# A change to a kernel

A Trainium2 kernel in raw Bass. Each change is traced through the code before it is run; then its result is given, and at the end why.

## The inputs

From the reference program:

~~~python
kernel_name = 'mk_vit_tower_d1_tok_img768_r4_0978e2'
~~~

The reference program's inputs, by name, type and shape:

~~~text
x: float32 [64, 3, 224, 224]
L0_tok_W: float32 [192, 768]
L0_tok_b: float32 [192]
L0_tok_class_token: float32 [1, 192]
L0_tok_pos_embed: float32 [197, 192]
L0_attn_w_qkv: float32 [192, 576]
L0_attn_w_proj: float32 [192, 192]
L0_attn_b_proj: float32 [192]
L0_ffn_router_w: float32 [8, 192]
L0_ffn_w1: float32 [8, 192, 768]
L0_ffn_b1: float32 [8, 768]
L0_ffn_w2: float32 [8, 768, 192]
L0_ffn_b2: float32 [8, 192]
~~~

## The kernel

This version passes the check below. Parts that the changes do not touch are left out, as marked.

~~~python
from contextlib import ExitStack
import numpy as np
import concourse.bass as bass
from concourse import mybir
F32 = mybir.dt.float32
F16 = mybir.dt.float16
BF16 = mybir.dt.bfloat16
U16 = mybir.dt.uint16
U32 = mybir.dt.uint32
I32 = mybir.dt.int32
ALU = mybir.AluOpType
ACT = mybir.ActivationFunctionType
AX = mybir.AxisListType
IMGS, CHANS, SIDE, NPATCH = 64, 3, 224, 14
PATCH = SIDE // NPATCH
SEQ = NPATCH * NPATCH + 1
D = 192
DIN = CHANS * PATCH * PATCH
KIN = DIN // 128
HEADS, DH = 12, 16
REACH = 6
TOKENS = IMGS * SEQ
WINDOWS, QUERIES, KEYS = 8, 30, 42
TRIO, QUADS = 3, 4
VKEYS, VCOLS = TRIO * KEYS, HEADS * (DH + 1)
SPAN = WINDOWS * QUERIES
ROWS = SPAN // 2
BLOCKS = -(-TOKENS // SPAN)
GROUPS = -(-BLOCKS // 2)
KEY_WIDTH = SPAN + 2 * REACH
H_RING, QK_RING, RING = 6, 3, 4
TAB_PARTS, TAB_ROWS = 110, 440
assert QUERIES + 2 * REACH == KEYS and TRIO * QUADS == HEADS and TAB_ROWS >= SEQ - 1 + SPAN
EXPERTS, FF = 8, 768
MF = FF // 128
WS = 64.0
EPS = 1e-5
MASKED = -1e30
CHOSEN = 2
NUMBER_AT = 2 * D
WEIGHT_AT = NUMBER_AT + 2
PAYLOAD = WEIGHT_AT + 2 * EXPERTS
BATCH = 384
PARTS = BATCH // 128
UPS = 4
REGION = TOKENS + BATCH
SPARE = EXPERTS * REGION
BATCHES = (CHOSEN * TOKENS + EXPERTS * (BATCH - 1)) // BATCH
HEAD = 11
EARLY_GROUP, EARLY_AT = 20, 51
EARLY_BLOCKS = 2 * (EARLY_GROUP + 1)
TWO_FROM, WIDE_FROM = 4, 9
LATE = BATCHES - HEAD
EARLY_STEPS, TABLE_STEPS = 23, 42
# ... lines 55 to 57 left out
THIRD_UP, THIRD_SHIFT = 171, 9
assert PARTS == 3 and all(n * THIRD_UP >> THIRD_SHIFT == n // 3 for n in range((TOKENS + BATCH) // 128 + 1))
STEPS, COUNTS_READ = 26, 13
PART_AT = (0, 5, 11, COUNTS_READ, STEPS)
STACK = [list(range(128)), list(range(128, 192)) + list(range(64)), list(range(64, 192))]
PRODUCTS = [(0, 0, 0), (1, 1, 0), (2, 2, 0), (0, 0, 1), (1, 1, 1)]
def need(eng, sem, value):
    if not isinstance(value, int) or value > 0:
        eng.wait_ge(sem, value)
def need_apart(eng, sem, value, met):
    eng.wait_ge(*met)
    eng.wait_ge(sem, value)
def pipeline(eng, body):
    for t in range(BLOCKS + 9):
        body(t)
def runs(t, behind):
    return behind <= t < BLOCKS + behind
def tile_rows(block, n):
    return max(0, min(ROWS, TOKENS - SPAN * block - ROWS * n))
def groups(t, behind):
    return (t - behind) // 2, (t - behind) % 2 == 0 and runs(t, behind)
PIECES = 3
PIECE_AT = [4, 5, 6, *range(9, BLOCKS, 2)][:PIECES * EXPERTS]
assert len(PIECE_AT) == PIECES * EXPERTS
def expert_piece(t):
    n = PIECE_AT.index(t) if t in PIECE_AT else None
    return (None, None) if n is None else divmod(n, PIECES)
def batch_pipeline(eng, body):
    with eng.Fori(0, (BATCHES - 2 - HEAD) // 4) as p:
        for k in range(HEAD, HEAD + 4):
            body(4 * p + k, k % 4, p + k // 4)
    for u in range(BATCHES - 2, BATCHES):
        body(u, u % 4, u // 4)
def vit_tower(nc, xt, w_embed, bias_tab, pos, w_qk, w_v, w_p, b_p, router, w1, b1, w2, b2,
              ident, band, above, numbers, token_no, fill, region_at, base_at, out):
    sorted_dram = nc.dram_tensor("sorted_scratch", (SPARE + BATCH, PAYLOAD), U16).ap()
    v_handle = nc.dram_tensor("v_scratch", (BLOCKS * SPAN + 2 * REACH, VCOLS), F32)
    v_dram = v_handle.ap()
    tab_dram = nc.dram_tensor("tab_scratch", (TAB_ROWS, D), F32).ap()
    with ExitStack() as ctx:
        def sb(name, shape, dt):
            return ctx.enter_context(nc.sbuf_tensor(name, shape, dt))
        def pb(name, shape, dt):
            return ctx.enter_context(nc.psum_tensor(name, shape, dt))
        def sem(name):
            return ctx.enter_context(nc.semaphore(name))
# ... lines 104 to 124 left out
        weights32["wr"] = sb("wr32", [128, 3, EXPERTS], F32)[:]
        wqk_both = sb("wqk_both", [128, 5 * D], F32)
        v_side = sb("v_side", [128, 5 * D // 2 + 3 * SPAN // 2 + 2 * VCOLS], F32)
        def three_two(both, cols):
            halves = both.bitcast(F16)
            return [halves[:, 0:3 * cols].rearrange("p (a c) -> p a c", a=3), halves[:, 3 * cols:].rearrange("p (a c) -> p a c", a=2)]
# ... lines 131 to 133 left out
        wqk, wv, wp, wr = weights16.values()
# ... lines 135 to 140 left out
        h1 = [sb(f"h1_{k}", [ROWS, 2, D], F32) for k in range(H_RING)]
        st1 = sb("st1", [ROWS, 2, 6], F32)
        mv1 = sb("mv1", [ROWS, 2, 2], F32)
        rs1 = sb("rs1", [ROWS, 2], F32)
        norm_side = sb("norm_side", [128, 4 * D], F32)
        xn1 = norm_side[0:ROWS, 0:2 * D].rearrange("p (n c) -> p n c", n=2)
# ... lines 147 to 163 left out
        def as_halves(space, m):
            return space.bitcast(F16).rearrange("p (m q) -> p m q", m=m)
# ... lines 166 to 189 left out
        xT2 = sb("xT2", [128, 2, 3, ROWS], F16)
# ... lines 191 to 195 left out
        logit = sb("logit", T8, F32)
# ... lines 197 to 203 left out
        near = pb("near", [128, 512], F32)
        token_bank = pb("token_bank", [128, 512], F32)
        far = pb("far", [128, 512], F32)
# ... lines 207 to 226 left out
        SENT, ADDED = 16 * 2 * CHOSEN, 16 * PARTS
        KDMA, VDMA = 16 * HEADS, 16 * TRIO
        def key_halves(h, block):
            chunk, at = (1, DH * h) if h < 8 else (2, 64 + DH * (h - 8))
            to = DH * (h % 8)
            return k_diag[to:to + DH, h], qk16[block % QK_RING][at:at + DH, chunk]
        def bank_of(u, m):
            if isinstance(u, int) and u < WIDE_FROM:
                return up[m % 2 if u >= TWO_FROM else 0]
            return up[m]
        def expert_of(eng, u):
            at = batch_expert[0:1, u:u + 1] if isinstance(u, int) else batch_expert[0:1, bass.ds(u, 1)]
            return eng.value_load(at, min_val=0, max_val=EXPERTS - 1)
        def last(u, back=0):
            return isinstance(u, int) and u >= BATCHES - 1 - back
        def nth_load(block):
            return 16 * (block // 2 + 1)
        block = ctx.enter_context(nc.Block())
        @block.sync
        def _(sp):
# ... lines 247 to 257 left out
            def load_tab(block):
                sp.dma_start(tab[block % 2][:], tab_dram[SPAN * block % SEQ:SPAN * block % SEQ + SPAN, :].rearrange("(n p) c -> p n c", n=2))\
                  .then_inc(s_tab[block % 2], 16)
            def load_band(block):
                sp.dma_start(band16[block % 2][:].rearrange("p n c -> p (n c)"), band[block]).then_inc(s_band[block % 2], 16)
# ... lines 263 to 273 left out
            def load(u, k):
                row = sp.value_load(batch_row[0:1, u:u + 1] if isinstance(u, int) else batch_row[0:1, bass.ds(u, 1)], min_val=0, max_val=SPARE)
                sp.dma_start(xT[k], sorted_dram[bass.ds(row, BATCH), 0:NUMBER_AT].bitcast(F16), transpose=True).then_inc(s_xT[k], 16)
                sp.dma_start(rows[k][:], sorted_dram[bass.ds(row, BATCH), NUMBER_AT:PAYLOAD].rearrange("(r p) c -> p r c", r=PARTS))\
                  .then_inc(s_rows[k], 16)
                sp.dma_start(bias2[k], b2[bass.ds(expert_of(sp, u), 1), :, :].rearrange("a p d -> (a p) d")).then_inc(s_rows[k], 16)
            def load_behind(u, k):
                need(sp, s["up_done"], MF * (u - 1))
                need(sp, s["meta_set"], u - 1)
                need(sp, s["biased"], u - 1)
                load(u + 2, (k + 2) % 4)
            def body(t):
                g, a = t - 2, t - 4
                if runs(t, 4):
# ... lines 288 to 290 left out
                    need(sp, s["scored"], 2 * a)
                    for h in range(8 if a < BLOCKS - 3 else HEADS):
                        sp.dma_start(*key_halves(h, a)).then_inc(s["k_diag_set"], 16)
                if runs(t, 3):
                    load_band(t - 3)
                if t == BLOCKS:
                    sp.wait_ge(s["table_step"], EARLY_STEPS)
                    for r in range(RING):
                        sp.wait_ge(s_sent[r], SENT * len(range(r, EARLY_BLOCKS, RING)))
                    sp.wait_ge(s["h1_set"], BLOCKS)
                    load(0, 0)
                if runs(t, 0) and t > 0:
                    need(sp, s["embedded"], t - 1)
                    sp.dma_start(patches[t % 2][:], xt[t]).then_inc(s_patch[t % 2], 16)
                    need(sp, s["h1_set"], t - 1)
                    load_tab(t)
                if runs(t, 2):
# ... lines 308 to 342 left out
            for e in range(EXPERTS):
                at = sp.value_load(end_i[0:1, e:e + 1], min_val=e * REGION, max_val=e * REGION + TOKENS)
                sp.dma_start(sorted_dram[bass.ds(at, BATCH), :].rearrange("(p r) c -> p r c", r=PARTS), fill_rows)\
                  .then_inc(s["filled"], 16)
            load_behind(WIDE_FROM - 1, (WIDE_FROM - 1) % 4)
# ... lines 348 to 353 left out
            def late(u, k, p):
                if not last(u, 1):
                    load_behind(u, k)
            batch_pipeline(sp, late)
        @block.gpsimd
        def _(pool):
# ... lines 360 to 369 left out
            pool.memset(v_diag[:], 0.0)
            pool.memset(v_rows[:], WS)
            pool.memset(k_diag[:], 0.0).then_inc(s["zero_mem"], 1)
            pool.memset(carrier[:], 0.0).then_inc(s["memory"], 1)
            def add_rows(u, k, p):
                pool.wait_ge(s["y_set"], u + 1)
                need(pool, s_added[1 - k % 2], ADDED * (2 * p + (k + 1) // 2))
                need(pool, s["carried"], u)
                if isinstance(u, int) and u == 0:
                    pool.wait_ge(s["memory"], 1)
                pool.tensor_tensor(carrier[:, 1:2], carrier[:, 0:1], carrier[:, 0:1], ALU.mult).then_inc(s["carried"], 1)
                for n in range(PARTS):
                    pool.indirect_dma_start(out=out, out_offset=bass.IndirectOffsetOnAxis(ap=token[k][:, n:n + 1], axis=0),
                                            in_=y[k % 2][:, n, :], in_offset=None, compute_op=ALU.add).then_inc(s_added[k % 2], 16)
            def rsqrt(mv, rs, number, n_th):
                pool.wait_ge(s["aggr" + number], n_th)
                pool.tensor_tensor(mv[:, :, 1], mv[:, :, 1], eps[0:ROWS, :], ALU.add).then_inc(s["var" + number], 1)
                pool.wait_ge(s["var" + number], n_th)
                need(pool, s["normed" + number], n_th - 1)
                pool.tensor_tensor(rs[:], mv[:, :, 1], half_pow[0:ROWS, :], ALU.pow).then_inc(s["rstd" + number], 1)
            def scatter(block, n):
                ring, rows = block // 2 % (RING // 2), tile_rows(block, n)
                for j in range(CHOSEN):
                    at = place[ring][0:rows, 2 * (block % 2) + n, j:j + 1]
                    pool.indirect_dma_start(out=sorted_dram, out_offset=bass.IndirectOffsetOnAxis(ap=at, axis=0),
                                            in_=payload[0:rows, 2 * (block % RING) + n, :], in_offset=None).then_inc(s_sent[block % RING], 16)
            def body(t):
# ... lines 397 to 399 left out
                if runs(t, 6):
                    pool.wait_ge(s["hi2"], b + 1)
                    at = 2 * (b % RING)
                    dst = payload[:, at:at + 2, :].bitcast(F16)
                    pool.tensor_tensor(dst[:, :, D:2 * D], xn2[:], dst[:, :, 0:D], ALU.subtract).then_inc(s["lo2"], 1)
                if t > BLOCKS + 1:
# ... lines 406 to 413 left out
                if runs(t, 0):
                    rsqrt(mv1, rs1, "1", f + 1)
                if t <= BLOCKS and runs(t, 9):
                    scatter(t - 9, 1)
                if runs(t, 0):
                    pool.wait_ge(s["hi1"], f + 1)
                    need(pool, s["turned1"], f)
                    pool.tensor_tensor(xs1[:, :, D:], xn1[:], xs1[:, :, 0:D], ALU.subtract).then_inc(s["lo1"], 1)
                if t < BLOCKS and runs(t, 5):
                    rsqrt(mv2, rs2, "2", d + 1)
# ... lines 424 to 438 left out
        def _(act):
# ... lines 440 to 443 left out
            for name, w in weights32.items():
                act.mul(weights16[name][0][:], w, WS).then_inc(s["weights"], 1)
            act.wait_ge(s["setup1"], 32)
            for row in (0, 32):
                act.mul(bp[row:row + 1, :], bp32[row:row + 1, :], WS).then_inc(s["weights"], 1)
            def pieces(bank):
                return bank[:].bitcast(F16)[:, 0:6 * ROWS].rearrange("p (n c r) -> p n c r", n=2, c=3)
            def gelu(u, k, m):
                if m == 0:
                    if isinstance(u, int) and u == 0:
                        act.wait_ge(s["table_step"], EARLY_STEPS)
                    act.wait_ge(s["meta_set"], u + 1)
                act.wait_ge(s["up_done"], MF * u + m + 1)
                need(act, s["lo_done"], MF // 2 * (u - 1) + m // 2 + 1)
                act.activation(act_out[:, m, :], bank_of(u, m), ACT.Gelu, bias=bias[k % 2][:, m:m + 1], scale=1.0 / WS).then_inc(s["gelu_done"], 1)
            def body(t):
                f, g, a, c, d, b = t, t - 1, t - 3, t - 4, t - 5, t - 6
                v = t - BLOCKS
                def early(*chunks):
                    for m in chunks:
                        if v >= 0:
                            gelu(v, v % 4, m)
# ... lines 466 to 480 left out
                def exponentials():
                    act.wait_ge(s["shifted"], 2 * (c + 1))
                    act.activation(flat, flat, ACT.Exp, scale=DH ** -0.5 / (WS * WS)).then_inc(s["exp_set"], 1)
                def high_routed():
                    act.wait_ge(s["normed2"], b + 1)
                    need(act, s_sent[b % RING], SENT * (b // RING))
                    at = 2 * (b % RING)
                    act.copy(payload[:, at:at + 2, 0:D].bitcast(F16), xn2[:]).then_inc(s["hi2"], 1)
                grp, due = groups(t, 8)
                def second_share():
                    act.wait_ge(s["step"], STEPS * grp + PART_AT[1] + 2)
                    act.activation(ratio[:], second[:], ACT.Exp).then_inc(s["weighed"], 1)
                def features():
                    act.wait_ge(s["turned1"], g + 1)
                    need(act, s["v_done"], g)
                    act.copy(xT1.rearrange("p c (n r) -> p n c r", n=2), pieces(token_bank)).then_inc(s["xT_set"], 1)
                def attended():
                    act.wait_ge(s["o_turned"], d + 1)
                    need(act, s["proj_done"], d)
                    act.copy(oT[:].rearrange("p c (x q) -> p c x q", q=QUERIES),
                             far[:].bitcast(F16)[:, 0:6 * 128].rearrange("p (c x r) -> p c x r", c=3, r=32)[:, :, :, 0:QUERIES]).then_inc(s["oT_set"], 1)
                def routed_features():
                    act.wait_ge(s["turned2"], b + 1)
                    need(act, s["routed"], b)
                    act.copy(xT2[:].rearrange("p n c r -> p (n c r)"), token_bank[:].bitcast(F16)[:, 0:6 * ROWS]).then_inc(s["xT2_set"], 1)
                def probabilities():
                    need(act, s["pv_done"], c)
                    for n in range(2):
                        act.wait_ge(s["prob_turned"], 2 * c + n + 1)
                        act.copy(pT[:, n].rearrange("p m q -> p (m q)"), scores[0:VKEYS, n, :]).then_inc(s["p_set"], 1)
                if v < 0:
# ... lines 512 to 523 left out
                    if runs(t, 4):
                        probabilities()
                else:
                    if runs(t, 1):
                        features()
                    if runs(t, 5):
                        attended()
                    early(1)
                    if runs(t, 4):
                        exponentials()
                    if due:
                        second_share()
                    if runs(t, 6):
                        high_routed()
                    early(2)
                    if runs(t, 4):
                        probabilities()
                    if runs(t, 6):
                        routed_features()
                    early(3)
                if runs(t, 6):
                    act.wait_ge(s["routed"], b + 1)
                    if b % 2 == 0:
                        need(act, s["marks_set"], b // 2)
                    at = 2 * (b % 2)
                    act.mul(logit[:, at:at + 2, :], far[0:ROWS, 0:2 * EXPERTS].rearrange("p (n e) -> p n e", n=2), 1.0 / WS)\
                       .then_inc(s["logit_set"], 1)
                if runs(t, 1):
                    act.wait_ge(s["qk_done"], g + 1)
                    need(act, s["scored"], 2 * (g - 2))
                    act.copy(qk16[g % QK_RING][:, :, 0, REACH:REACH + SPAN], qk[:, 0:3, 0:SPAN]).then_inc(s["qk_hi_set"], 1)
                    act.wait_ge(s["v_done"], g + 1)
                    need(act, s["v_out"], 16 * g)
                    if t == 1:
                        act.wait_ge(s["zero_mem"], 2)
                    act.copy(v_rows[:, :, :, 0:DH], token_bank[0:ROWS, 0:2 * D].rearrange("p (n x e) -> p n x e", n=2, e=DH)).then_inc(s["v_set"], 1)
                early(4, 5)
                if runs(t, 0):
                    act.wait_ge(s["normed1"], f + 1)
                    need(act, s["turned1"], f)
                    act.copy(xs1[:, :, 0:D], xn1[:]).then_inc(s["hi1"], 1)
                if runs(t, 5):
                    act.wait_ge(s["h2_set"], d + 1)
                    at = SPAN * d
                    if d < BLOCKS - 1:
                        act.dma_start(out[at:at + SPAN, :].rearrange("(n p) c -> p n c", n=2), h2[:]).then_inc(s["h2_out"], 16)
                    else:
                        for n in range(2):
                            rows = tile_rows(d, n)
                            act.dma_start(out[at + ROWS * n:at + ROWS * n + rows, :], h2[0:rows, n, :]).then_inc(s["h2_out"], 16)
                if piece == 0:
                    act.wait_ge(s["staged"], 32 * (e + 1))
                    act.mul(w1s[0][:, e, 0, :], stage1[:, 0, :], WS).then_inc(s["split_hi"], 1)
                if piece == 1:
                    act.mul(w1s[0][:, e, 1:3, :], stage1[:, 1:3, :], WS).then_inc(s["split_hi"], 1)
                if piece == 2:
                    act.mul(w2s[0][:, e], stage2[:], WS).then_inc(s["split_hi"], 1)
                if runs(t, 4):
                    act.wait_ge(s["norm_done"], c + 1)
# ... lines 583 to 588 left out
            def late(u, k, p):
                if not last(u):
                    for m in range(MF):
                        gelu(u + 1, k + 1, m)
# ... lines 593 to 595 left out
        def _(dve):
            dve.wait_ge(s["rows_in"], 32)
            dve.tensor_tensor(bias_rows, bias_rows, pos_rows, ALU.add).then_inc(s["tab_set"], 1)
            def statistics(h, st, mv, number, n_th):
                need(dve, s["rstd" + number], n_th - 1)
                for n in range(2):
                    ins = dve.bn_stats(st[:, n, :], h[:, n, :])
                ins.then_inc(s["stats" + number], 1)
                need_apart(dve, s["stats" + number], n_th, (s["rows_in"], 32))
                for n in range(2):
                    ins = dve.bn_aggr(mv[:, n, :], st[:, n, :])
                ins.then_inc(s["aggr" + number], 1)
            def normalise(h, mv, rs, xn, number, n_th):
                dve.wait_ge(s["rstd" + number], n_th)
                need(dve, s["lo" + number], n_th - 1)
                for n in range(2):
                    ins = dve.tensor_scalar(xn[:, n, :], h[:, n, :], mv[:, n, 0:1], rs[:, n:n + 1], ALU.subtract, ALU.mult)
                ins.then_inc(s["normed" + number], 1)
            def over_experts(x):
                return x[:].unsqueeze(2).to_broadcast(T8)
            def route_steps(grp, part):
                gk, ring, tiles = grp % 2, grp % (RING // 2), 2 * min(2, BLOCKS - 2 * grp)
                count = [PART_AT[part]]
                def then(ins):
                    count[0] += 1
                    ins.then_inc(s["step"], 1)
                    dve.wait_ge(s["step"], STEPS * grp + count[0])
                def choose(j):
                    then(dve.tensor_reduce(best[:], tmp[:], AX.X, ALU.max))
                    then(dve.tensor_tensor(chosen[j][:], tmp[:], over_experts(best), ALU.is_equal))
                ranks = rank[:].unsqueeze(1).to_broadcast(T8)
                if part == 0:
                    dve.wait_ge(s["logit_set"], min(2 * grp + 2, BLOCKS))
                    then(dve.tensor_reduce(top[:], logit[:], AX.X, ALU.max))
                    then(dve.tensor_tensor(logit[:], logit[:], over_experts(top), ALU.subtract))
                    then(dve.scalar_tensor_tensor(out=tmp[:], in0=logit[:], scalar=0.0, in1=ranks, op0=ALU.is_ge, op1=ALU.mult))
                    choose(0)
                if part == 1:
                    then(dve.scalar_tensor_tensor(out=logit[:], in0=chosen[0][:], scalar=MASKED, in1=logit[:], op0=ALU.mult, op1=ALU.add))
                    then(dve.tensor_reduce(second[:], logit[:], AX.X, ALU.max))
                    then(dve.tensor_tensor(tmp[:], logit[:], over_experts(second), ALU.is_ge))
                    then(dve.tensor_tensor(tmp[:], tmp[:], ranks, ALU.mult))
                    choose(1)
                    dve.tensor_tensor(marks[:], chosen[0][:], chosen[1][:], ALU.add).then_inc(s["marks_set"], 1)
                if part == 2:
                    dve.wait_ge(s["counted"], grp + 1)
                    old, new = region_end[gk], region_end[1 - gk]
                    then(dve.tensor_tensor(tmp[:], counts[:, 0:4, :], old[0:ROWS, :].unsqueeze(1).to_broadcast(T8), ALU.add))
                    then(dve.tensor_tensor(new[0:ROWS, :], counts[:, 4, :], old[0:ROWS, :], ALU.add))
                if part == 3:
                    for j in range(CHOSEN):
                        then(dve.tensor_tensor(scaled[j][:], chosen[j][:], tmp[:], ALU.mult))
                        then(dve.tensor_reduce(place_f[:, :, j], scaled[j][:], AX.X, ALU.add))
                    then(dve.tensor_scalar(place[ring][:, 0:tiles], place_f[:, 0:tiles], 0.0, None, ALU.add))
                    dve.wait_ge(s["weighed"], grp + 1)
                    then(dve.tensor_scalar(best[:], ratio[:], 1.0, None, ALU.add))
                    then(dve.reciprocal(best[:], best[:]))
                    then(dve.tensor_tensor(ratio[:], ratio[:], best[:], ALU.mult))
                    for j, share in enumerate((best, ratio)):
                        then(dve.scalar_tensor_tensor(out=scaled[j][:], in0=chosen[j][:], scalar=1.0, in1=over_experts(share),
                                                      op0=ALU.mult, op1=ALU.mult))
                    mine = payload[:, 4 * ring:4 * ring + tiles, :]
                    then(dve.tensor_tensor(mine[:, :, WEIGHT_AT:PAYLOAD].bitcast(F32), scaled[0][:, 0:tiles], scaled[1][:, 0:tiles], ALU.add))
                    then(dve.tensor_scalar(mine[:, :, NUMBER_AT:WEIGHT_AT].bitcast(U32).rearrange("p n c -> p (n c)"), token_at[:, 0:tiles], 0.0, None, ALU.add))
                    then(dve.tensor_scalar(token_at[:], token_at[:], 2.0 * SPAN, None, ALU.add))
                assert count[0] == PART_AT[part + 1], count[0]
            steps = [0]
            def then(ins):
                steps[0] += 1
                ins.then_inc(s["table_step"], 1)
                dve.wait_ge(s["table_step"], steps[0])
            def table_parts(space, slots):
                sizes = [slots * (EXPERTS + 1), slots] + [2 * EXPERTS] * 4 + [EXPERTS + 2] * 2 + [EXPERTS] * 2
                at = [sum(sizes[:n]) for n in range(len(sizes) + 1)]
                return [space[:, i:j] for i, j in zip(at, at[1:])], space[:, at[2]:at[8]]
            def count_batches(space, ends, rounding, starts, slots):
                (_, _, *prefix, _, _, count, count_i), cleared = table_parts(space, slots)
                count_i = count_i.bitcast(I32)
                then(dve.memset(cleared, 0.0))
                then(dve.tensor_tensor(count, ends, starts[:, 0:EXPERTS], ALU.subtract))
                then(dve.tensor_scalar(count_i, count, float(rounding), None, ALU.add))
                then(dve.tensor_scalar(count_i, count_i, 7, None, ALU.logical_shift_right))
                then(dve.tensor_scalar(count_i, count_i, float(THIRD_UP), None, ALU.mult))
                then(dve.tensor_scalar(count_i, count_i, THIRD_SHIFT, None, ALU.logical_shift_right))
                then(dve.tensor_copy(prefix[0][:, EXPERTS:], count_i))
                for n in range(3):
                    then(dve.tensor_tensor(prefix[n + 1][:, EXPERTS:], prefix[n][:, EXPERTS:], prefix[n][:, EXPERTS - 2 ** n:2 * EXPERTS - 2 ** n], ALU.add))
            def list_batches(space, starts, first_slot, slots):
                MAP = [1, slots, EXPERTS + 1]
# ... lines 685 to 699 left out
            def count_early():
                dve.wait_ge(s["numbers_in"], 32)
                count_batches(table_space[0], region_end[(EARLY_GROUP + 1) % 2][0:1, :], 0, base[0], HEAD)
            def list_early():
                begins, full, taken = list_batches(table_space[0], base[0], 0, HEAD)
                taken = taken[:, 0:EXPERTS + 1]
                then(dve.tensor_scalar(taken[:, 0:EXPERTS], begins[:, 0:EXPERTS], -1.0, float(HEAD), ALU.mult, ALU.add))
                then(dve.scalar_tensor_tensor(out=taken[:, 0:EXPERTS], in0=taken[:, 0:EXPERTS], scalar=0.0, in1=full, op0=ALU.max, op1=ALU.min))
                then(dve.memset(taken[:, EXPERTS:], 0.0))
                then(dve.scalar_tensor_tensor(out=base[1], in0=taken, scalar=float(BATCH), in1=base[0], op0=ALU.mult, op1=ALU.add))
                assert steps[0] == EARLY_STEPS, steps[0]
            def meta(u, k, p):
                e = expert_of(dve, u)
                dve.wait_ge(s_rows[k], 32 * (p + 1))
                need(dve, s["gelu_done"], MF * (u - 1))
                dve.tensor_scalar(bias[k % 2][:], b1s[:, bass.ds(e, 1), :].rearrange("p a m -> p (a m)"), 0.0, None, ALU.add)
                dve.tensor_scalar(weight[k][:], rows[k][:, :, WEIGHT_AT - NUMBER_AT:].bitcast(F32)[:, :, bass.ds(e, 1)].rearrange("p n a -> p (n a)"),
                                  0.0, None, ALU.add)
                dve.tensor_copy(token[k][:], rows[k][:, :, 0:WEIGHT_AT - NUMBER_AT].bitcast(U32).rearrange("p n a -> p (n a)"))\
                   .then_inc(s["meta_set"], 1)
            def split(u, k, j):
                m = slice(2 * j, 2 * j + 2)
                dve.wait_ge(s["gelu_done"], MF * u + 2 * j + 2)
                need(dve, s["down_done"], u - 1)
                dve.tensor_copy(g_hi[k % 2][:, m, :], act_out[:, m, :]).then_inc(s["hi_done"], 1)
                dve.wait_ge(s["hi_done"], MF // 2 * u + j + 1)
                dve.tensor_tensor(g_lo[k % 2][:, m, :], act_out[:, m, :], g_hi[k % 2][:, m, :], ALU.subtract).then_inc(s["lo_done"], 1)
            WIDE = [128, PARTS, D]
            def add_bias(u, k):
                dve.wait_ge(s["down_done"], u + 1)
                dve.scalar_tensor_tensor(out=y[k % 2], in0=down, scalar=1.0 / WS, in1=bias2[k].unsqueeze(1).to_broadcast(WIDE), op0=ALU.mult, op1=ALU.add)\
                   .then_inc(s["biased"], 1)
            def weigh(u, k):
                dve.wait_ge(s["biased"], u + 1)
                dve.tensor_tensor(y[k % 2], y[k % 2], weight[k][:].unsqueeze(2).to_broadcast(WIDE), ALU.mult).then_inc(s["y_set"], 1)
            def finish(u, k, p):
                need(dve, s_added[k % 2], ADDED * (2 * p + k // 2))
                if not last(u, 1):
                    meta(u + 2, (k + 2) % 4, p + (k + 2) // 4)
                add_bias(u, k)
                weigh(u, k)
            def body(t):
# ... lines 742 to 747 left out
                    list_batches(table_space[1], base[1], HEAD, LATE)
                    assert steps[0] == TABLE_STEPS, steps[0]
                if runs(t, 6):
                    normalise(h2, mv2, rs2, xn2, "2", b + 1)
                if v == 0:
                    dve.wait_ge(s["b1_in"], 16)
                    meta(0, 0, 0)
                if due:
                    route_steps(grp, 1)
                if v >= 0:
                    split(v, v % 4, 0)
                if runs(t, 0):
                    dve.wait_ge(s["embedded"], f + 1)
                    dve.wait_ge(s_tab[f % 2], nth_load(f))
                    dve.tensor_tensor(h1[f % H_RING][:], near[0:ROWS, 0:2 * D].rearrange("p (n c) -> p n c", n=2), tab[f % 2][:],
                                      ALU.add).then_inc(s["h1_set"], 1)
                    dve.wait_ge(s["h1_set"], f + 1)
                    statistics(h1[f % H_RING], st1, mv1, "1", f + 1)
                if runs(t, 0):
                    normalise(h1[f % H_RING], mv1, rs1, xn1, "1", f + 1)
                if t == 0:
                    for n, name in enumerate(weights32):
                        dve.wait_ge(s["weights"], n + 1)
                        hi, lo = weights16[name]
                        dve.scalar_tensor_tensor(out=lo[:], in0=weights32[name][:, 0:2, :], scalar=WS, in1=hi[:, 0:2, :],
                                                 op0=ALU.mult, op1=ALU.subtract)
                    dve.wait_ge(s["weights"], 6)
                    dve.scalar_tensor_tensor(out=bp[32:33, :], in0=bp32[32:33, :], scalar=WS, in1=bp[32:33, :],
                                             op0=ALU.mult, op1=ALU.subtract).then_inc(s["setup2"], 1)
                if due:
                    route_steps(grp, 2)
                    route_steps(grp, 3)
                    if grp == GROUPS - 1:
                        dve.tensor_copy(end_i, region_end[GROUPS % 2][0:1, :]).then_inc(s["end_set"], 1)
                if v >= 0:
                    split(v, v % 4, 1)
                if t == EARLY_AT - 2:
                    count_early()
                if t == EARLY_AT:
                    list_early()
                e, piece = expert_piece(t)
                if e is not None:
                    dve.wait_ge(s["split_hi"], PIECES * e + piece + 1)
                    if piece == 2:
                        ins = dve.scalar_tensor_tensor(out=w2s[1][:, e], in0=stage2[:], scalar=WS, in1=w2s[0][:, e], op0=ALU.mult, op1=ALU.subtract)
                    else:
                        ins = dve.scalar_tensor_tensor(out=w1s[1][:, e, piece, :], in0=stage1[:, piece, :], scalar=WS, in1=w1s[0][:, e, piece, :],
                                                       op0=ALU.mult, op1=ALU.subtract)
                    ins.then_inc(s["split_lo"], 1)
                if due_0:
                    route_steps(grp_0, 0)
                if runs(t, 1):
                    dve.wait_ge(s["qk_hi_set"], g + 1)
                    new, old = qk16[g % QK_RING], qk16[(g - 1) % QK_RING]
                    dve.tensor_tensor(new[:, :, 1, REACH:REACH + SPAN], qk[:, 0:3, 0:SPAN], new[:, :, 0, REACH:REACH + SPAN],
                                      ALU.subtract).then_inc(s["qk_main"], 1)
                    if g == 0:
                        dve.wait_ge(s["qk_main"], 1)
                        dve.tensor_copy(new[:, 1:3, :, REACH + SPAN:], new[:, 1:3, :, REACH:2 * REACH]).then_inc(s["qk_lo_set"], 1)
                    else:
                        dve.tensor_copy(new[:, 1:3, :, 0:REACH], old[:, 1:3, :, SPAN:SPAN + REACH])
                        dve.wait_ge(s["qk_main"], g + 1)
                        dve.tensor_copy(old[:, 1:3, :, REACH + SPAN:], new[:, 1:3, :, REACH:2 * REACH]).then_inc(s["qk_lo_set"], 1)
                if runs(t, 5):
                    dve.wait_ge(s["proj_done"], d + 1)
                    need(dve, s["h2_out"], 16 * d)
                    dve.scalar_tensor_tensor(out=h2[:].rearrange("p n c -> p (n c)"), in0=far[0:ROWS, 0:2 * D], scalar=1.0 / WS,
                                             in1=h1[d % H_RING][:].rearrange("p n c -> p (n c)"), op0=ALU.mult, op1=ALU.add).then_inc(s["h2_set"], 1)
                    dve.wait_ge(s["h2_set"], d + 1)
                    statistics(h2, st2, mv2, "2", d + 1)
# ... lines 818 to 851 left out
            def late(u, k, p):
                if not last(u):
                    for j in range(MF // 2):
                        split(u + 1, k + 1, j)
                finish(u, k, p)
            batch_pipeline(dve, late)
        @block.tensor
        def _(pe):
            def turn(src, dst, place):
                rows = src.shape[0]
                for n in range(2):
                    for c in range(3):
                        at = place(n, c)
                        ins = pe.transpose(dst[:, at:at + rows], src[:, n, 128 * c:128 * c + 128], ident16[0:rows, 0:rows])
                return ins
            def up_chunk(u, k, p, e, m):
                if m == 0:
                    pe.wait_ge(s_xT[k], 16 * (p + 1))
                if not isinstance(u, int) or u > WIDE_FROM:
                    pe.wait_ge(s["gelu_done"], MF * (u - 1) + m + 1)
                elif u == 0 and m == 0:
                    pe.wait_ge(s["h1_set"], BLOCKS)
                elif u < TWO_FROM or (u, m) == (TWO_FROM, 0):
                    pe.wait_ge(s["gelu_done"], MF * u + m)
                elif u < WIDE_FROM:
                    if (u, m) == (TWO_FROM, 1):
                        pe.wait_ge(s["p_set"], 2 * BLOCKS)
                    pe.wait_ge(s["gelu_done"], MF * u + m - 1)
                elif m == 0:
                    pe.wait_ge(s["gelu_done"], MF * u)
                elif m == 3:
                    pe.wait_ge(s["xT2_set"], BLOCKS)
                elif m == 4:
                    pe.wait_ge(s["logit_set"], BLOCKS)
                    pe.wait_ge(s["h2_set"], BLOCKS)
                elif m == 5:
                    pe.wait_ge(s["norm_done"], BLOCKS)
                    pe.wait_ge(s["step"], STEPS * (GROUPS - 1) + COUNTS_READ)
                for j, (c, w, h) in enumerate(PRODUCTS):
                    ins = pe.matmul(bank_of(u, m), w1s[h][:, bass.ds(e, 1), w, 128 * m:128 * m + 128].rearrange("p a c -> p (a c)"),
                                    xT[k][:, c, :], start=(j == 0), stop=(j == len(PRODUCTS) - 1))
# ... lines 893 to 908 left out
            def body(t):
# ... lines 910 to 917 left out
                def early(*chunks):
                    for m in chunks:
                        if v >= 0:
                            up_chunk(v, v % 4, v // 4, of_up, m)
                        if v > 0:
                            if v == 1 and m == 0:
                                pe.wait_ge(s["qk_main"], BLOCKS)
                            down_part(v - 1, (v - 1) % 4, of_down, m)
                if t == 0:
                    pe.wait_ge(s["first_in"], 16)
                if t == 1:
                    pe.wait_ge(s["zero_mem"], 2)
                    pe.wait_ge(s["setup2"], 2)
                def embed(n):
                    for x in range(KIN):
                        ins = pe.matmul(near[0:ROWS, n * D:n * D + D], patches[f % 2][:, x, n * ROWS:n * ROWS + ROWS],
                                        we[:, x, :], start=(x == 0), stop=(x == KIN - 1))
                    return ins
                if runs(t, 0):
                    pe.wait_ge(s_patch[f % 2], nth_load(f))
                    need(pe, s["h1_set"], f)
                    embed(0)
                    embed(1).then_inc(s["embedded"], 1)
                grp, counted = groups(t, 8)
                early(0)
                if runs(t, 1):
                    pe.wait_ge(s["lo1"], g + 1)
                    need(pe, s["v_set"], g)
                    turn(xs1, token_bank[:].bitcast(F16), lambda n, c: (3 * n + c) * ROWS).then_inc(s["turned1"], 1)
                if runs(t, 5):
                    pe.wait_ge(s["o_lo_set"], d + 1)
                    need(pe, s["h2_set"], d)
                    turn(os_, far[:].bitcast(F16), lambda n, c: (2 * c + n) * 128).then_inc(s["o_turned"], 1)
                early(1)
                if v > 0:
                    early(2)
                if runs(t, 4):
                    pe.wait_ge(s["exp_set"], c + 1)
                    for n in range(2):
                        for m in range(QUADS):
# ... lines 958 to 962 left out
                if counted:
# ... lines 964 to 966 left out
                    for n in range(5):
                        for i in range(min(n + 1, tiles)):
                            rows = tile_rows(2 * grp + i // 2, i % 2)
                            ins = pe.matmul(counts[:, n, :], (above16 if i == n else ones16)[0:rows, 0:ROWS], marks[0:rows, i, :],
                                            start=(i == 0), stop=(i == min(n, tiles - 1)))
                    ins.then_inc(s["counted"], 1)
                if runs(t, 6):
                    pe.wait_ge(s["lo2"], b + 1)
                    if runs(t, 1):
                        pe.wait_ge(s["xT_set"], g + 1)
                    else:
                        pe.wait_ge(s["v_set"], BLOCKS)
                        pe.wait_ge(s["xT2_set"], b)
                    slot_of = 2 * (b % RING)
                    turn(payload[:, slot_of:slot_of + 2, :].bitcast(F16), token_bank[:].bitcast(F16), lambda n, c: (3 * n + c) * ROWS)\
                        .then_inc(s["turned2"], 1)
                if runs(t, 1):
                    pe.wait_ge(s["xT_set"], g + 1)
                    need(pe, s["qk_main"], g)
                    for j in range(3):
                        for i, (x, w, half) in enumerate(PRODUCTS):
                            ins = pe.matmul(qk[:, j, 0:SPAN], wqk[half][:, w, 128 * j:128 * j + 128], xT1[:, x, :],
                                            start=(i == 0), stop=(i == len(PRODUCTS) - 1))
                    ins.then_inc(s["qk_done"], 1)
                early(3)
                if runs(t, 6):
                    pe.wait_ge(s["xT2_set"], b + 1)
                    if runs(t, 5):
                        pe.wait_ge(s["oT_set"], d + 1)
                    else:
                        pe.wait_ge(s["h2_set"], BLOCKS)
                    for n in range(2):
                        for j, (x, w, half) in enumerate(PRODUCTS):
                            ins = pe.matmul(far[0:ROWS, n * EXPERTS:(n + 1) * EXPERTS], xT2[:, n, x, :], wr[half][:, w, :],
                                            start=(j == 0), stop=(j == len(PRODUCTS) - 1))
                    ins.then_inc(s["routed"], 1)
                if runs(t, 1):
                    for n in range(2):
                        for j, (x, w, half) in enumerate(PRODUCTS):
                            ins = pe.matmul(token_bank[0:ROWS, n * D:n * D + D], xT1[:, x, n * ROWS:n * ROWS + ROWS], wv[half][:, w, :],
                                            start=(j == 0), stop=(j == len(PRODUCTS) - 1))
                    ins.then_inc(s["v_done"], 1)
                early(4)
                if runs(t, 5):
                    pe.wait_ge(s["oT_set"], d + 1)
                    if runs(t, 6):
                        pe.wait_ge(s["logit_set"], b + 1)
                    for n in range(2):
                        dst = far[0:ROWS, n * D:n * D + D]
                        pe.matmul(dst, ones16[:, 0:ROWS], bp[:], start=True, stop=False)
                        for j, (x, w, half) in enumerate(PRODUCTS):
                            ins = pe.matmul(dst, oT[:, x, n * ROWS:n * ROWS + ROWS], wp[half][:, w, :], start=False, stop=(j == len(PRODUCTS) - 1))
                    ins.then_inc(s["proj_done"], 1)
                early(5)
                if runs(t, 4):
                    pe.wait_ge(s["p_set"], 2 * (c + 1))
                    pe.wait_ge(s["v_in"], VDMA * (c + 1))
                    need(pe, s["norm_done"], c)
                    if counted:
                        pe.wait_ge(s["step"], STEPS * grp + COUNTS_READ)
                    for n in range(2):
                        for m in range(QUADS):
                            for w in range(4):
                                at = n * VCOLS + m * TRIO * (DH + 1)
                                values = v_diag[:, 4 * n + w, :].rearrange("p (r m e) -> p r m e", r=TRIO, m=QUADS)[:, :, m, :]
                                ins = pe.matmul(mixed[32 * w:32 * w + 32, at:at + TRIO * (DH + 1)].rearrange("p (r e) -> p r e", r=TRIO),
                                                pT[:, n, m, 32 * w:32 * w + 32], values, start=True, stop=True)
                    ins.then_inc(s["pv_done"], 1)
                if runs(t, 3):
# ... lines 1036 to 1040 left out
                    for n in range(2):
                        for j, (of_q, of_k) in enumerate(((0, 0), (1, 0), (0, 1))):
                            for chunk, heads in ((0, slice(0, 8)), (2, slice(8, HEADS))):
                                for w in range(4):
                                    at = QUERIES * (4 * n + w)
                                    dst = scores[32 * w:32 * w + 32, n, heads.start * KEYS:heads.stop * KEYS]
                                    ins = pe.matmul(dst.rearrange("p (h c) -> p h c", c=KEYS),
                                                    qk16[a % QK_RING][:, chunk, of_q, REACH + at:REACH + at + 32],
                                                    k_diag[:, heads, of_k, at:at + KEYS], start=False, stop=(j == 2 and chunk == 2))
                        ins.then_inc(s["scored"], 1)
            pipeline(pe, body)
            def up_product(u, k, p):
                e = expert_of(pe, u)
                for m in range(MF):
                    up_chunk(u, k, p, e, m)
            def down_product(u, k):
                e = expert_of(pe, u)
                for i in range(2 * PARTS):
                    down_part(u, k, e, i)
# ... lines 1060 to 1065 left out
            def late(u, k, p):
                if not last(u):
                    up_product(u + 1, (k + 1) % 4, p + (k + 1) // 4)
                down_product(u, k)
            batch_pipeline(pe, late)
def lay_out(x, L0_tok_W, L0_tok_b, L0_tok_class_token, L0_tok_pos_embed, L0_attn_w_qkv, L0_attn_w_proj,
# ... lines 1072 to 1079 left out
    def repeated(a):
        return np.asarray(a)[np.arange(TAB_ROWS) % SEQ].reshape(TAB_PARTS, -1)
    def stacked(w):
        return np.ascontiguousarray(np.asarray(w)[np.array(STACK)].transpose(1, 0, 2))
# ... lines 1084 to 1089 left out
    for block in range(BLOCKS):
        for n in range(2):
            start = SPAN * block + QUERIES * (4 * n + r // 32)
            key, query = start - REACH + c, start + r % 32
            near = (abs(key - query) <= REACH) & (key >= 0) & (key // SEQ == query // SEQ)
            seen[block, :, n] = near | (r % 32 >= QUERIES) | (query >= TOKENS)
    band = np.where(seen, f(0.0), f(MASKED)).view(np.uint32) >> 16
    fill = np.zeros((128, PARTS, PAYLOAD), np.uint16)
# ... lines 1098 to 1121 left out
def kernel(**inputs):
# ... lines 1123 to 1126 left out
    for name, a in lay_out(**inputs).items():
        a = np.ascontiguousarray(a)
        arrays[f"in_{name}"] = a
        args[name] = nc.dram_tensor(f"in_{name}", a.shape, mybir.dt.from_np(a.dtype), kind="ExternalInput").ap()
    args["out"] = nc.dram_tensor("out_0", (TOKENS + BATCH, D), F32, kind="ExternalOutput").ap()
# ... lines 1132 to 1135 left out
~~~

## The check

Each version is built for the chip and then run in the instruction-level simulator with its race detector on. The run must end, and the outputs must be finite and agree with the reference within bounds. A version can fail by a data race, a semaphore race, a deadlock, NaN or inf, wrong values, a read of memory that it has not written, or a refusal by the build. The simulator fills memory that was never written with NaN and refuses most reads of bytes that still belong to an earlier tile.

## Change 1, to the kernel above

~~~diff
--- before.py
+++ after.py
@@ -546,7 +546,7 @@
                     if b % 2 == 0:
                         need(act, s["marks_set"], b // 2)
                     at = 2 * (b % 2)
-                    act.mul(logit[:, at:at + 2, :], far[0:ROWS, 0:2 * EXPERTS].rearrange("p (n e) -> p n e", n=2), 1.0 / WS)\
+                    act.mul(logit[:, at:at + 2, :], (near if t < BLOCKS else far)[0:ROWS, 0:2 * EXPERTS].rearrange("p (n e) -> p n e", n=2), 1.0 / WS)\
                        .then_inc(s["logit_set"], 1)
                 if runs(t, 1):
                     act.wait_ge(s["qk_done"], g + 1)
@@ -763,8 +763,6 @@
                                       ALU.add).then_inc(s["h1_set"], 1)
                     dve.wait_ge(s["h1_set"], f + 1)
                     statistics(h1[f % H_RING], st1, mv1, "1", f + 1)
-                if runs(t, 0):
-                    normalise(h1[f % H_RING], mv1, rs1, xn1, "1", f + 1)
                 if t == 0:
                     for n, name in enumerate(weights32):
                         dve.wait_ge(s["weights"], n + 1)
@@ -794,6 +792,8 @@
                         ins = dve.scalar_tensor_tensor(out=w1s[1][:, e, piece, :], in0=stage1[:, piece, :], scalar=WS, in1=w1s[0][:, e, piece, :],
                                                        op0=ALU.mult, op1=ALU.subtract)
                     ins.then_inc(s["split_lo"], 1)
+                if runs(t, 0):
+                    normalise(h1[f % H_RING], mv1, rs1, xn1, "1", f + 1)
                 if due_0:
                     route_steps(grp_0, 0)
                 if runs(t, 1):
@@ -936,6 +936,7 @@
                 if runs(t, 0):
                     pe.wait_ge(s_patch[f % 2], nth_load(f))
                     need(pe, s["h1_set"], f)
+                    need(pe, s["logit_set"], t - 6)
                     embed(0)
                     embed(1).then_inc(s["embedded"], 1)
                 grp, counted = groups(t, 8)
@@ -991,13 +992,15 @@
                 early(3)
                 if runs(t, 6):
                     pe.wait_ge(s["xT2_set"], b + 1)
-                    if runs(t, 5):
+                    if t < BLOCKS:
+                        pe.wait_ge(s["h1_set"], t + 1)
+                    elif runs(t, 5):
                         pe.wait_ge(s["oT_set"], d + 1)
                     else:
                         pe.wait_ge(s["h2_set"], BLOCKS)
                     for n in range(2):
                         for j, (x, w, half) in enumerate(PRODUCTS):
-                            ins = pe.matmul(far[0:ROWS, n * EXPERTS:(n + 1) * EXPERTS], xT2[:, n, x, :], wr[half][:, w, :],
+                            ins = pe.matmul((near if t < BLOCKS else far)[0:ROWS, n * EXPERTS:(n + 1) * EXPERTS], xT2[:, n, x, :], wr[half][:, w, :],
                                             start=(j == 0), stop=(j == len(PRODUCTS) - 1))
                     ins.then_inc(s["routed"], 1)
                 if runs(t, 1):
@@ -1009,7 +1012,7 @@
                 early(4)
                 if runs(t, 5):
                     pe.wait_ge(s["oT_set"], d + 1)
-                    if runs(t, 6):
+                    if t >= BLOCKS:
                         pe.wait_ge(s["logit_set"], b + 1)
                     for n in range(2):
                         dst = far[0:ROWS, n * D:n * D + D]
~~~

### Trace

1. The hunks, in order.
 - Scalar engine: the `logit` read takes `near` for t < BLOCKS, otherwise `far`; columns 0:16.
 - Vector engine: `normalise(h1...)` leaves its place after `statistics`.
 - Vector engine: it returns after the expert piece, before `route_steps(grp_0, 0)`; touches `xn1`, `normed1`.
 - Tensor engine: the embedding gains `need(pe, s["logit_set"], t - 6)`.
 - Tensor engine: routing waits `h1_set` t+1 instead of `oT_set` for t < BLOCKS and writes `near`.
 - Tensor engine: the projection waits `logit_set` only for t >= BLOCKS.

2. Constants: TOKENS = 64·197 = 12608, SPAN = 240, so BLOCKS = 53. Trip 52 is the last with an embedding; v = 0 at trip 53. Routing runs from trip 6, so `near` carries logits in trips 6 to 52, blocks 0 to 46.

3. Can the moved `normalise` close a cycle with the expert piece? The vector engine now waits `split_hi` at trip t before `normed1` t+1, and the scalar engine waits `normed1` before its `split_hi` multiplies. The scalar engine's choice of `piece` is left out. However, at trip 5 its multiplies also follow `act.wait_ge(s["h2_set"], d + 1)`, while the vector engine sets that count after its own piece of trip 5. A same-trip piece would already hang the passing kernel, so the scalar piece must come in an earlier trip. The cycle does not form.

4. Do the routing parts now ahead of `normalise` need it? Part 2 waits `counted`; the printed tensor waits before it at trip t need `lo1` t and `exp_set`, not `lo1` t+1. Part 3 waits `weighed`, issued on the scalar queue before `hi1`. Part 0, which waits for this trip's logits, stays after `normalise`. `xn1` is still guarded by `need(dve, s["lo" + number], n_th - 1)`. No failure here.

5. Can the new tensor waits hang? At trip 6 the embedding's count is 0 and is skipped; at trip 7 it is 1, given by the scalar engine in trip 6; at trip 52 it is 46, from trip 51. Routing at trip 6 waits `h1_set` 7, which the vector engine issues after `embedded` 7, already issued earlier in that tensor trip. Its `tab` load directly follows the patch load the embedding needed, with only older counts between. These waits can be met.

6. Inside the loop, is `near` ordered? The routing write waits `h1_set` t+1, after the vector read. The next embedding waits both `h1_set` t and `logit_set` t-6, after the scalar read. For t < BLOCKS `far` no longer holds logits, so the projection's dropped wait guards nothing there. At trip 53 routing uses `far`, after `oT_set`, and the projection waits `logit_set`. Operands are legal: the scalar engine may read fp32 PSUM.

7. What writes `near` after trip 52? The definition of `up` is left out, but `up_chunk(0, ..., m=0)` waits `pe.wait_ge(s["h1_set"], BLOCKS)`. `near` is the PSUM bank released by `h1_set`; `far`, `token_bank` and the others have their waits at later chunks. So `up[0]` is `near`, which also explains the diff's switch at t < BLOCKS.

8. Trip 52: routing writes `near` and raises `routed` to 47; the scalar engine then reads `near` and raises `logit_set` to 47. Trip 53: the embedding, with its new wait, is skipped because `runs(53, 0)` is false. `early(0)` waits `s_xT[0]` 16 and `h1_set` 53 and writes the bank. Does either cover the read? `h1_set` 53 comes from the vector engine before routing of trip 52 even starts. The load behind `s_xT[0]` waits `table_step` 23 (trip 51), sends of the first 42 blocks, and `h1_set` 53.

9. Is there another path? In trip 52 the tensor engine later waits `oT_set` and `p_set`, both issued on the scalar queue before the logit read; `step` 26·22+13 needs no logits of block 46. The projection formerly waited `logit_set` 47 here and now does not. `v_set` 51 belongs to scalar trip 51. `lo1` 53 would cover the read through `hi1`, but its wait follows `early(0)`. A few score and body waits are left out; the printed ones supply no order.

10. The PSUM page of the Trainium skill says two engines on one bank and quadrant collide and need a semaphore guard. The scalar read of block 46's logits and the first expert product into `near` lack one. Deadlock suspicions closed; the forecast is a data race at the handover from trip 52 to 53, subject only to the unseen `up` list and waits.

Verdict before the run: it fails with a data race (chance of passing: 12 in 100).

### Result

The version failed with a data race.

~~~text
PsumBankConflict: PSUM bank conflict (core 0): PE WRITE(near) and the earlier Activation READ(near) both use PSUM bank 0, partitions 0-31, and nothing orders them: the earlier instruction is Activation instruction #909 and engine PE is only synchronized with Activation instructions through #908.
Prior Instruction I-6105 : ACT Activation wait:S[marks_set]>=23 out=[dt.float32@logit_set:[[32, 120], [1, 16]]] in=[dt.float32@near_set:[[512, 120], [1, 16]], 0, 0.015625, 0] func=ActivationFunctionType.Identity  update:S[logit_set]++1
Current Instruction I-21554 :  PE Matmult out=[dt.float32@near_set:[[512, 128], [1, 384]]] in=[dt.float16@tabs_set:[[1536, 128], [1, 384]], dt.float16@w1_hi_set:R[PE_tmp_21552][[18432, 128], [1, 128]]] start_tensor_calc=True stop_tensor_calc=False tile_size=(128, 128) tile_position=(0, 0) 
~~~

## Trying a fix

Steps 7 to 10 found this fault. Activation #909 is block 46's logit read of `near` (bank 0), which raises `logit_set` to 47; PE I-21554 is the first matmul of `up_chunk` 0, ordered only through #908. That chunk must wait for count 47, `BLOCKS - 6`.

~~~diff
--- before.py
+++ after.py
@@ -872,4 +872,5 @@
                 elif u == 0 and m == 0:
                     pe.wait_ge(s["h1_set"], BLOCKS)
+                    pe.wait_ge(s["logit_set"], BLOCKS - 6)
                 elif u < TWO_FROM or (u, m) == (TWO_FROM, 0):
                     pe.wait_ge(s["gelu_done"], MF * u + m)
~~~

Count 47 follows the last scalar read of logits in `near`, so the expert chunk comes after it. The count is reachable: its `routed` 47 is issued in tensor trip 52, and the passing kernel's projection waited for the same 47 there. Increment 48 needs routing of trip 53, after this wait, so it cannot race. The remaining risk is an ordering in left-out lines that rested on the projection's dropped waits or on the old place of `normalise`. Chance of passing: 87 in 100.

The patched version passed the check.

The run confirms that the one added wait closes the race and that no other fault shows in the check; the patched version was not run on a chip. It cures the fault: count 47 is raised by the read itself, so no spare order is added. The whole change is kept; only an overlap of the first expert chunk with that read is given up. No hunk was tested alone, so the moved `normalise` is not proven by itself.

## Why change 1 failed

The rule that decides the case is in the message and on the PSUM page of the Trainium skill: a TensorE write and a ScalarE read of one bank and quadrant must be ordered. In the passing kernel those logits lay in `far`, and the reader of `near` to release was the vector engine's `h1` add, so `h1_set` sufficed. That page reports an error and wrong read data on collision; whether the two accesses overlap on a chip was not measured.

The trace in hindsight. The forecast was right, for the right cause. Steps 7 to 9 decided it, and the patched version's pass agrees with them.

Step 6 shifts its index: "The next embedding waits both `h1_set` t and `logit_set` t-6" holds only with t as the embedding's own trip, while the sentence before it uses t for the routing's trip. After routing in trip t, the next embedding is in trip t+1 and waits for `h1_set` t+1 and `logit_set` t-5; the ordering conclusion stands.

Step 7 inferred `up[0]` from waits, as the list is left out; the message's write to `near` confirms it. Step 9's place for `oT_set`, step 4's trip for part 0 and, for trips before 53, its place for `weighed` rested on left-out lines. The failing run also settled step 9's doubt that an unseen wait might order the pair.

To carry over. When a change gives a PSUM bank a new reader on another engine, check every later writer of that bank, including the one after the loop phase that reuses it under another name, for an order after that read: a wait on the reader's semaphore, or a chain of other waits that already implies it. A new wait inside a conditional block does not help on the trip where the block is skipped.
